# A change to a kernel

A Trainium2 kernel in raw Bass. Each change is traced through the code before it is run; then its result is given, and at the end why.

## The inputs

From the reference program:

~~~python
kernel_name = 'mk_metaformer_d1_conv_nhwc128_9d13c5'
~~~

The reference program's inputs, by name, type and shape:

~~~text
x: float32 [4, 256, 128, 128]
L0_conv_wq: float32 [256, 256]
L0_conv_wk: float32 [256, 256]
L0_conv_wv: float32 [256, 256]
L0_conv_wo: float32 [256, 256]
L0_conv_rq: float32 [16, 16, 128, 128]
L0_conv_rk: float32 [16, 16, 128, 128]
L0_conv_rv: float32 [16, 16, 128, 128]
L0_conv_Gq: float32 [16, 1, 1, 1]
L0_conv_Gk: float32 [16, 1, 1, 1]
L0_conv_Gv1: float32 [16, 1, 1, 1]
L0_conv_Gv2: float32 [16, 1, 1, 1]
L0_ffn_gate_w: float32 [64, 128]
L0_ffn_gate_b: float32 [64]
L0_ffn_weight1: float32 [64, 129, 512]
L0_ffn_weight2: float32 [64, 513, 128]
~~~

## The kernel

This version passes the check below. Parts that the changes do not touch are left out, as marked.

~~~python
from contextlib import ExitStack
import concourse.bass as bass
from concourse import mybir
P = 128
ALU = mybir.AluOpType
ACT = mybir.ActivationFunctionType
BF16 = mybir.dt.bfloat16
F32 = mybir.dt.float32
U32 = mybir.dt.uint32
AX_X = mybir.AxisListType.X
N, C, H, W = 4, 256, 128, 128
NH = 16
HD = C // NH
PIX = H * W
CHALF = C // P
EXPERTS, TOPK, HID = 64, 8, 512
CONV_EPS, TOKEN_EPS = 1e-6, 1e-5
ROOT = float(C) ** -0.25
BANK = 512
class Scope:
    def __init__(self, nc, ctx, phase):
        self.nc, self.ctx, self.phase = nc, ctx, phase
    def sb(self, name, shape, dt=F32):
        return self.ctx.enter_context(self.nc.sbuf_tensor(f"{self.phase}_{name}", shape, dt))
    def ps(self, name, shape, dt=F32):
        return self.ctx.enter_context(self.nc.psum_tensor(f"{self.phase}_{name}", shape, dt))
    def sem(self, name):
        return self.ctx.enter_context(self.nc.semaphore(f"{self.phase}_{name}"))
# ... lines 29 to 49 left out
        rv_loaded = [s.sem(f"rv_loaded{u}") for u in range(2)]
# ... lines 51 to 77 left out
        def _(act):
            with act.Fori(0, NH // 2) as i:
                for u in range(2):
                    act.wait_ge(rv_copied, 4 * (2 * i + u) + 8)
                    act.dma_start(d["rv_t"][bass.ds(2 * i + u, 1)].rearrange("h w x -> (h w) x"),
                                  rv_out[u][:, :, :].rearrange("w j c -> w (j c)")).then_inc(rv_stored[u], 16)
            for u in range(2):
                act.wait_ge(rv_stored[u], 16 * (NH // 2 + 1))
# ... lines 86 to 112 left out
        def _(pool):
            make_identity(pool, ident, ident_zero, ident_ready)
# ... lines 115 to 134 left out
ROWS = 8
CHUNK = ROWS * W
NCHUNK = N * PIX // CHUNK
GROUPS = CHALF * ROWS
class LayerNorm:
    TICKS = 8
# ... lines 141 to 187 left out
def project(nc, d):
    with ExitStack() as ctx:
        s = Scope(nc, ctx, "proj")
        TILES = 8
# ... lines 192 to 204 left out
        v_done, v_read = s.sem("v_done"), s.sem("v_read")
        stored = [s.sem(f"stored{u}") for u in range(2)]
        v_stored = [s.sem(f"v_stored{u}") for u in range(2)]
# ... lines 208 to 228 left out
                def normalise(m, v):
                    dve.wait_ge(x_loaded[v], 16 * m + 32 - 16 * v)
                    ln.mean_of(dve, x[v][:, :, :], m)
                    ln.centre(dve, x[v][:, :, :], m).then_inc(centred, 1)
                    ln.variance(dve, m)
                    dve.wait_ge(v_done, 4 * m + 4)
                    ln.scale(dve, xn[v][:, :, :].rearrange("c a (i w) -> c (a i) w", w=W), m).then_inc(xn_ready, 1)
# ... lines 236 to 254 left out
                def store(m, v):
                    act.wait_ge(qk_read, TILES * m + TILES + 4)
                    act.dma_start(d["qk"][:, bass.ds(m * CHUNK, CHUNK)].rearrange("(t o) x -> o t x", t=4), qk_out[v][:, :, :]).then_inc(stored[v], 16)
                    act.wait_ge(v_read, 4 * m + 8)
                    act.dma_start(d["v_t"][:, :, bass.ds(m * ROWS, ROWS), :].rearrange("h w i c -> w h (i c)"),
                                  v_out[v][:, :, :, :].rearrange("w h i c -> w h (i c)")).then_inc(v_stored[v], 16)
# ... lines 261 to 307 left out
IU = 64
HU = H // IU
UPH = N * HU
UNITS = NH * UPH
G = 4
JG = W // G
JB = BANK // IU
ROUNDS = JG // JB
PR = 8
PIECES = IU // PR
FILLS = IU // 16
QROWS = 32
QUARTERS = IU // QROWS
JT = 4 * JB
TILES_R = JG // JT
STORES_R = W // JT
def attend(nc, d):
    with ExitStack() as ctx:
        s = Scope(nc, ctx, "att")
        rs = s.sb("rs", [P, JG, W])
        gain = s.sb("gain", [P, 1])
        qk = s.sb("qk", [P, IU, JG])
        own_q = [s.sb(f"own_q{b}", [P, QROWS // G, W]) for b in range(2)]
        own_k = [s.sb(f"own_k{b}", [P, QROWS // G, W]) for b in range(2)]
        rv = s.sb("rv", [P, W, HD])
        vt = s.sb("vt", [P, IU, HD])
        scores = [s.sb(f"scores{v}", [P, IU, W]) for v in range(2)]
        att_v = [s.sb(f"att_v{b}", [P, 4, W]) for b in range(2)]
        att_r = s.sb("att_r", [P, IU, JT])
        negmax, total, inverse = ([s.sb(f"{n}{v}", [P, IU]) for v in range(2)] for n in ("negmax", "total", "inverse"))
        ps = s.ps("ps", [P, 8, BANK])
        rs_loaded, gain_loaded, rs_ready, qk_loaded, rv_loaded, v_loaded = (s.sem(n) for n in ("rs_loaded", "gain_loaded", "rs_ready", "qk_loaded", "rv_loaded", "v_loaded"))
        own_loaded = [s.sem(f"own_loaded{b}") for b in range(2)]
        rel_done, own_done, rel_read, added = (s.sem(n) for n in ("rel_done", "own_done", "rel_read", "added"))
        maxed, exped, summed, inverted, normed = (s.sem(n) for n in ("maxed", "exped", "summed", "inverted", "normed"))
        v_done, r_done, v_read, r_read = (s.sem(n) for n in ("v_done", "r_done", "v_read", "r_read"))
        v_stored = [s.sem(f"v_stored{b}") for b in range(2)]
        r_stored = s.sem("r_stored")
        block = ctx.enter_context(nc.Block())
        def steps(eng, step):
            step(0, 0, True, False, False)
            step(1, 1, True, True, False)
            with eng.Fori(1, UNITS // 2) as i:
                for v in range(2):
                    step(2 * i + v, v, True, True)
            step(UNITS, 0, False, True)
        def later(eng, semaphore, value):
            if not (isinstance(value, int) and value <= 0):
                eng.wait_ge(semaphore, value)
        @block.sync
        def _(sp):
            tables = (d["rq"], d["rk"])
            att_v_out = d["att_v"].rearrange("n c (i w) -> n c i w", w=W)
            def load_relative(h, u):
                later(sp, rel_done, ROUNDS * u)
                for g in range(G):
                    for t in range(2):
                        at = slice(32 * g + HD * t, 32 * g + HD * t + HD)
                        sp.dma_start(rs[at, :, :].rearrange("c j w -> c (j w)"),
                                     tables[t][:, bass.ds(h, 1), g * JG:(g + 1) * JG, :].rearrange("c h j w -> (c h) (j w)")).then_inc(rs_loaded, 16)
                        sp.dma_start(gain[at, :], d["gain_t"][t, bass.ds(h, 1)].to_broadcast([HD, 1])).then_inc(gain_loaded, 16)
            def load_qk(h, k, u):
                later(sp, rel_done, ROUNDS * u)
                pixel = (k // HU) * PIX + (k % HU) * IU * W
                for g in range(G):
                    sp.dma_start(qk[32 * g:32 * g + 32, :, :],
                                 d["qk"][bass.ds(h * 32, 32), pixel:pixel + IU * W].rearrange("r (i w) -> r i w", w=W)[:, :, g * JG:(g + 1) * JG]).then_inc(qk_loaded, 16)
            def load_own(h, k, u, q):
                later(sp, own_done, PIECES * u + (q - 1) * (PIECES // QUARTERS))
                pixel = (k // HU) * PIX + (k % HU) * IU * W + q * QROWS * W
                for t, tile in ((0, own_q), (1, own_k)):
                    for g in range(G):
                        rows = d["qk"][bass.ds(h * 32 + t * HD, HD), pixel:pixel + QROWS * W].rearrange("r (a x) -> r a x", a=QROWS // 16)
                        sp.dma_start(tile[q % 2][32 * g:32 * g + HD, :, :].rearrange("r (a i) w -> r a (i w)", i=4),
                                     rows[:, :, 4 * g * W:(4 * g + 4) * W]).then_inc(own_loaded[q % 2], 16)
            def load_v(h, k, u):
                later(sp, v_done, FILLS * u)
                row = (k // HU) * H + (k % HU) * IU
                sp.dma_start(vt[:, :, :].rearrange("w i c -> w (i c)"),
                             d["v_t"][bass.ds(h, 1), :, row:row + IU, :].rearrange("h w i c -> (h w) (i c)")).then_inc(v_loaded, 16)
            def load_rv(h, u):
                later(sp, r_done, FILLS * u)
                sp.dma_start(rv[:, :, :].rearrange("w j c -> w (j c)"), d["rv_t"][bass.ds(h, 1)].rearrange("h w x -> (h w) x")).then_inc(rv_loaded, 16)
            def store_v(h, k, u, b):
                sp.wait_ge(v_read, FILLS * u + b + 1)
                n, row = k // HU, (k % HU) * IU + 16 * b
                for g in range(G):
                    sp.dma_start(att_v_out[n, bass.ds(h * HD, HD), row:row + 16, :].rearrange("c (r g) w -> c r g w", g=G)[:, :, g, :],
                                 att_v[b % 2][32 * g:32 * g + HD, :, :]).then_inc(v_stored[b % 2], 16)
            def store_r(h, k, u, b):
                sp.wait_ge(r_read, FILLS * u + 4 * b + 4)
                n, row = k // HU, (k % HU) * IU
                for g in range(G):
                    sp.dma_start(d["att_r"][n, bass.ds(h * HD, HD), g * TILES_R + b, row:row + IU, :], att_r[32 * g:32 * g + HD, :, :]).then_inc(r_stored, 16)
            def unit(h, k, u, first, last):
                nh, nk = (h, k + 1) if k + 1 < UPH else (h + 1, 0)
                ph, pk = (h, k - 1) if k else (h - 1, UPH - 1)
                if not last:
                    if k == UPH - 1:
                        load_relative(nh, u + 1)
                    load_qk(nh, nk, u + 1)
                for q in range(QUARTERS):
                    if q + 2 < QUARTERS:
                        load_own(h, k, u, q + 2)
                    elif not last:
                        load_own(nh, nk, u + 1, q + 2 - QUARTERS)
                    if not first:
                        for b in range(q * PIECES // QUARTERS, min(FILLS, (q + 1) * PIECES // QUARTERS)):
                            store_v(ph, pk, u - 1, b)
                load_v(h, k, u - 1)
                if not first:
                    for b in range(TILES_R):
                        store_r(ph, pk, u - 1, b)
                if k == 0:
                    load_rv(h, u - 1)
            load_relative(0, 0)
            load_qk(0, 0, 0)
            for q in range(2):
                load_own(0, 0, 0, q)
            for k in range(UPH):
                unit(0, k, k, k == 0, False)
            with sp.Fori(1, NH - 1) as h:
                for k in range(UPH):
                    unit(h, k, UPH * h + k, False, False)
            for k in range(UPH):
                unit(NH - 1, k, UPH * (NH - 1) + k, False, k == UPH - 1)
            for b in range(FILLS):
                store_v(NH - 1, UPH - 1, UNITS - 1, b)
            for b in range(TILES_R):
                store_r(NH - 1, UPH - 1, UNITS - 1, b)
            for b in range(2):
                sp.wait_ge(v_stored[b], 64 * (FILLS // 2) * UNITS)
            sp.wait_ge(r_stored, 64 * TILES_R * UNITS)
        @block.tensor
        def _(pe):
            def relative(u, t):
                if t == 0:
                    pe.wait_ge(rs_ready, u // UPH + 1)
                    pe.wait_ge(qk_loaded, 64 * u + 64)
                    later(pe, added, PIECES * u)
                elif t == 1:
                    later(pe, r_read, FILLS * (u - 1))
                    later(pe, v_read, FILLS * (u - 1))
                else:
                    pe.wait_ge(rel_read, ROUNDS * u + t - 1)
                for jj in range(JB):
                    for g in range(G):
                        last = pe.matmul(ps[:, 4 * (t % 2) + g, jj * IU:(jj + 1) * IU], rs[32 * g:32 * g + 32, t * JB + jj, :],
                                         qk[32 * g:32 * g + 32, :, t * JB + jj], start=True, stop=True, tile_position=(32 * g, 0))
                last.then_inc(rel_done, 1)
            def own_scores(u, p):
                q = p // (PIECES // QUARTERS)
                if p % (PIECES // QUARTERS) == 0:
                    pe.wait_ge(own_loaded[q % 2], 128 * ((QUARTERS // 2) * u + q // 2 + 1))
                if p < 2:
                    pe.wait_ge(rel_read, ROUNDS * u + ROUNDS - 1)
                else:
                    pe.wait_ge(added, PIECES * u + p - 1)
                for r in range(4):
                    for gg in range(2):
                        g = 2 * (p % 2) + gg
                        at = ((p % (PIECES // QUARTERS)) // 2) * 4 + r
                        last = pe.matmul(ps[:, g, r * W:(r + 1) * W], own_k[q % 2][32 * g:32 * g + HD, at, :], own_q[q % 2][32 * g:32 * g + HD, at, :],
                                         start=True, stop=True, tile_position=(32 * g, 0))
                last.then_inc(own_done, 1)
            def sums_with_v(u, v, b):
                if b == 0:
                    pe.wait_ge(v_loaded, 16 * u + 16)
                if b < 4 and isinstance(u, int) and u == UNITS - 1:
                    pe.wait_ge(r_read, FILLS * u)
                elif b < 4:
                    pe.wait_ge(rel_read, ROUNDS * (u + 2))
                else:
                    pe.wait_ge(v_read, FILLS * u + b - 3)
                pe.wait_ge(normed, PIECES * u + 2 * b + 2)
                for r in range(4):
                    for g in range(G):
                        i = 16 * b + 4 * r + g
                        last = pe.matmul(ps[32 * g:32 * g + HD, 4 + b % 4, r * W:(r + 1) * W], vt[:, i, :], scores[v][:, i, :],
                                         start=True, stop=True, tile_position=(0, 32 * g))
                last.then_inc(v_done, 1)
            def sums_with_r(u, v, b):
                if b == 0:
                    pe.wait_ge(rv_loaded, (u // UPH) * 16 + 16)
                    pe.wait_ge(normed, PIECES * u + PIECES)
                if b < 4:
                    pe.wait_ge(v_read, FILLS * u + FILLS - 3 + b)
                else:
                    pe.wait_ge(r_read, FILLS * u + b - 3)
                for jj in range(JB):
                    for g in range(G):
                        last = pe.matmul(ps[32 * g:32 * g + HD, 4 + b % 4, jj * IU:(jj + 1) * IU], rv[:, g * JG + b * JB + jj, :], scores[v][:, :, g * JG + b * JB + jj],
                                         start=True, stop=True, tile_position=(0, 32 * g))
                last.then_inc(r_done, 1)
            def step(u, v, now, before, second=True):
                if now:
                    for t in range(ROUNDS):
                        relative(u, t)
                for p in range(PIECES):
                    if now:
                        own_scores(u, p)
                    if before and 1 <= p <= FILLS:
                        sums_with_v(u - 1, 1 - v, p - 1)
                    if before and p >= FILLS:
                        sums_with_r(u - 1, 1 - v, p - FILLS)
            steps(pe, step)
        @block.scalar
        def _(act):
            def read_relative(u, v, t):
                act.wait_ge(rel_done, ROUNDS * u + t + 1)
                if t == 0:
                    later(act, r_done, FILLS * (u - 1))
                for gg in range(2):
                    last = act.activation(scores[v][:, :, :].rearrange("w i (g j) -> w i g j", g=G)[:, :, 2 * gg:2 * gg + 2, t * JB:(t + 1) * JB],
                                          ps[:, 4 * (t % 2) + 2 * gg:4 * (t % 2) + 2 * gg + 2, :].rearrange("w g (j i) -> w i g j", i=IU), ACT.Copy)
                last.then_inc(rel_read, 1)
            def exp_piece(u, v, p):
                act.wait_ge(maxed, PIECES * u + p + 1)
                for r in range(PR):
                    i = p * PR + r
                    last = act.activation(scores[v][:, i, :], scores[v][:, i, :], ACT.Exp, bias=negmax[v][:, i:i + 1])
                last.then_inc(exped, 1)
            def read_r(u, b):
                act.wait_ge(r_done, FILLS * u + b + 1)
                if b % 4 == 0:
                    later(act, r_stored, 64 * (TILES_R * u + b // 4))
                act.activation(att_r[:, :, (b % 4) * JB:(b % 4 + 1) * JB], ps[:, 4 + b % 4, :].rearrange("p (j i) -> p i j", i=IU), ACT.Copy).then_inc(r_read, 1)
            LATE = 1
            def step(u, v, now, before, second=True):
                for t in range(ROUNDS):
                    if now:
                        read_relative(u, v, t)
                    if before and t == 1:
                        for p in range(PIECES - LATE, PIECES):
                            exp_piece(u - 1, 1 - v, p)
                for p in range(PIECES - LATE):
                    if now:
                        exp_piece(u, v, p)
                    if before and p >= PIECES - FILLS + 1:
                        read_r(u - 1, p - (PIECES - FILLS + 1))
                if before:
                    for b in range(FILLS - LATE - 1, FILLS):
                        read_r(u - 1, b)
            steps(act, step)
        @block.vector
        def _(dve):
            def sums(u, v, p):
                rows = slice(p * PR, (p + 1) * PR)
                dve.wait_ge(exped, PIECES * u + p + 1)
                dve.tensor_reduce(total[v][:, rows], scores[v][:, rows, :], AX_X, ALU.add).then_inc(summed, 1)
                dve.wait_ge(summed, PIECES * u + p + 1)
                dve.reciprocal(inverse[v][:, rows], total[v][:, rows]).then_inc(inverted, 1)
            def read_v(u, b):
                dve.wait_ge(v_done, FILLS * u + b + 1)
                later(dve, v_stored[b % 2], 64 * ((FILLS // 2) * u + b // 2))
                dve.tensor_copy(att_v[b % 2][:, :, :].rearrange("p r w -> p (r w)"), ps[:, 4 + b % 4, :]).then_inc(v_read, 1)
            def add(u, v, p):
                rows = slice(p * PR, (p + 1) * PR)
                dve.wait_ge(own_done, PIECES * u + p + 1)
                if p == 0:
                    dve.wait_ge(rel_read, ROUNDS * u + ROUNDS)
                dve.tensor_tensor(scores[v][:, rows, :], ps[:, 2 * (p % 2):2 * (p % 2) + 2, :].rearrange("w b (i j) -> w (b i) j", j=W), scores[v][:, rows, :], ALU.add).then_inc(added, 1)
            def largest(u, v, p):
                rows = slice(p * PR, (p + 1) * PR)
                dve.wait_ge(added, PIECES * u + p + 1)
                dve.tensor_reduce(negmax[v][:, rows], scores[v][:, rows, :], AX_X, ALU.max, negate=True).then_inc(maxed, 1)
            EARLY = PIECES // 8
            def step(u, v, now, before, second=True):
                for p in range(PIECES):
                    if now:
                        add(u, v, p)
                        if p:
                            largest(u, v, p - 1)
                    if before and 2 <= p < FILLS + 2:
                        read_v(u - 1, p - 2)
                    if now and p >= PIECES - EARLY:
                        sums(u, v, p - (PIECES - EARLY))
                if now:
                    largest(u, v, PIECES - 1)
                    for p in range(EARLY, PIECES):
                        sums(u, v, p)
            steps(dve, step)
        @block.gpsimd
        def _(pool):
            def scale_relative(h):
                pool.wait_ge(rs_loaded, 128 * h + 128)
                pool.wait_ge(gain_loaded, 128 * h + 128)
                pool.tensor_tensor(rs[:, :, :], rs[:, :, :], gain[:, :].unsqueeze(2).broadcast_to([P, JG, W]), ALU.mult).then_inc(rs_ready, 1)
            def normalise(u, v, p):
                rows = slice(p * PR, (p + 1) * PR)
                pool.wait_ge(inverted, PIECES * u + p + 1)
                pool.tensor_tensor(scores[v][:, rows, :], scores[v][:, rows, :], inverse[v][:, rows].unsqueeze(2).broadcast_to([P, PR, W]),
                                   ALU.mult).then_inc(normed, 1)
            def head(h, last):
                for k in range(UPH):
                    for p in range(PIECES):
                        if k == UPH - 1 and p == PIECES // 2 and not last:
                            scale_relative(h + 1)
                        normalise(UPH * h + k, k % 2, p)
            scale_relative(0)
# ... lines 608 to 610 left out
def combine(nc, d):
    with ExitStack() as ctx:
        s = Scope(nc, ctx, "comb")
        PER = H // ROWS
# ... lines 615 to 643 left out
        DMAS = 2 + 2 + 2
        def images(eng, body, after=None):
# ... lines 646 to 678 left out
        def _(pool):
            make_identity(pool, ident, ident_zero, ident_ready)
            pool.sem_inc(att_ready, 4)
            with pool.Fori(0, N * PER // 2) as i:
                for u in range(2):
                    k = 2 * i + u
                    pool.wait_ge(loaded[u], i * 16 * DMAS + 16 * DMAS)
                    pool.wait_ge(y_done, 4 * k + 4)
                    for a in range(CHALF):
                        pool.tensor_tensor(att[u][:, a, :].rearrange("c (i g j) -> c i g j", i=ROWS, g=STORES_R),
                                           sum_v[u][:, a, :].rearrange("c (i g j) -> c i g j", i=ROWS, g=STORES_R),
                                           sum_r[u][:, a].rearrange("c g i j -> c i g j"), ALU.add).then_inc(att_ready, 1)
# ... lines 691 to 807 left out
SLOTS = N * TOPK // 2
COLS = TOPK // 2
TOKENS = N * C * H
SKIP = 2 * TOKENS
def experts(nc, d):
    with ExitStack() as ctx:
        s = Scope(nc, ctx, "exp")
        GE = 8
        HC = HID // P
# ... lines 817 to 835 left out
        rows = s.sb("rows", [P, SLOTS, W])
# ... lines 837 to 841 left out
        earlier = s.sb("earlier", [P, COLS, COLS * P])
# ... lines 843 to 908 left out
        def _(dve):
# ... lines 910 to 986 left out
            GROUPS_E = EXPERTS // GE
# ... lines 988 to 1006 left out
        def _(act):
            act.wait_ge(m["offs"], 3)
            act.activation(expo[:, :, :], off[:, :, :], ACT.Exp).then_inc(m["expd"], 1)
            ln.square(act, m["centred"], 1)
            ln.root(act, 0)
            with act.Fori(0, EXPERTS // GE // 2) as i:
                for u in range(2):
                    act.wait_ge(m["hid_biased"], 2 * i + u + 1)
                    act.activation(hid[u][:, :, :], hid_in[u][:, :, :], ACT.Gelu).then_inc(m["hid_ready"], 1)
# ... lines 1016 to 1065 left out
PHASES = (prepare, project, attend, combine, experts)
def build(nc, d, phases=PHASES):
    def scratch(name, shape, dt=F32):
        d[name] = nc.dram_tensor(name, shape, dt, kind="Internal").ap()
# ... lines 1070 to 1081 left out
_INS = ["x", "L0_conv_wq", "L0_conv_wk", "L0_conv_wv", "L0_conv_wo", "L0_conv_rq", "L0_conv_rk", "L0_conv_rv",
        "L0_conv_Gq", "L0_conv_Gk", "L0_conv_Gv1", "L0_conv_Gv2",
        "L0_ffn_gate_w", "L0_ffn_gate_b", "L0_ffn_weight1", "L0_ffn_weight2"]
def kernel(**inputs):
# ... lines 1086 to 1091 left out
    for name in _INS:
# ... lines 1093 to 1095 left out
        d[short] = nc.dram_tensor(f"in_{name}_dram", a.shape, _mybir.dt.from_np(a.dtype), kind="ExternalInput").ap()
    d["out"] = nc.dram_tensor("out_0_dram", (N, C, H, W), F32, kind="ExternalOutput").ap()
# ... lines 1098 to 1101 left out
~~~

## The check

Each version is built for the chip and then run in the instruction-level simulator with its race detector on. The run must end, and the outputs must be finite and agree with the reference within bounds. A version can fail by a data race, a semaphore race, a deadlock, NaN or inf, wrong values, a read of memory that it has not written, or a refusal by the build. The simulator fills memory that was never written with NaN and refuses most reads of bytes that still belong to an earlier tile.

## Change 1, to the kernel above

~~~diff
--- before.py
+++ after.py
@@ -309,6 +309,7 @@
 HU = H // IU
 UPH = N * HU
 UNITS = NH * UPH
+BUFS = 4
 G = 4
 JG = W // G
 JB = BANK // IU
@@ -316,210 +317,242 @@
 PR = 8
 PIECES = IU // PR
 FILLS = IU // 16
-QROWS = 32
-QUARTERS = IU // QROWS
-JT = 4 * JB
-TILES_R = JG // JT
+HROWS = IU // 2
+JT = JG
 STORES_R = W // JT
 def attend(nc, d):
     with ExitStack() as ctx:
         s = Scope(nc, ctx, "att")
         rs = s.sb("rs", [P, JG, W])
         gain = s.sb("gain", [P, 1])
-        qk = s.sb("qk", [P, IU, JG])
-        own_q = [s.sb(f"own_q{b}", [P, QROWS // G, W]) for b in range(2)]
-        own_k = [s.sb(f"own_k{b}", [P, QROWS // G, W]) for b in range(2)]
+        qk = [s.sb(f"qk{b}", [P, IU, JG]) for b in range(2)]
+        own = [s.sb(f"own{b}", [P, 2, HROWS // G, W]) for b in range(2)]
         rv = s.sb("rv", [P, W, HD])
         vt = s.sb("vt", [P, IU, HD])
-        scores = [s.sb(f"scores{v}", [P, IU, W]) for v in range(2)]
-        att_v = [s.sb(f"att_v{b}", [P, 4, W]) for b in range(2)]
+        scores = [s.sb(f"scores{v}", [P, IU, W]) for v in range(BUFS)]
+        att_v = s.sb("att_v", [P, FILLS, 4, W])
         att_r = s.sb("att_r", [P, IU, JT])
-        negmax, total, inverse = ([s.sb(f"{n}{v}", [P, IU]) for v in range(2)] for n in ("negmax", "total", "inverse"))
+        negmax, total, inverse = ([s.sb(f"{n}{v}", [P, IU]) for v in range(BUFS)] for n in ("negmax", "total", "inverse"))
         ps = s.ps("ps", [P, 8, BANK])
-        rs_loaded, gain_loaded, rs_ready, qk_loaded, rv_loaded, v_loaded = (s.sem(n) for n in ("rs_loaded", "gain_loaded", "rs_ready", "qk_loaded", "rv_loaded", "v_loaded"))
+        rs_loaded = [s.sem(f"rs_loaded{a}") for a in range(2)]
+        rs_ready = [s.sem(f"rs_ready{a}") for a in range(2)]
+        qk_loaded = [s.sem(f"qk_loaded{b}") for b in range(2)]
         own_loaded = [s.sem(f"own_loaded{b}") for b in range(2)]
+        gain_loaded, rv_loaded, v_loaded = (s.sem(n) for n in ("gain_loaded", "rv_loaded", "v_loaded"))
         rel_done, own_done, rel_read, added = (s.sem(n) for n in ("rel_done", "own_done", "rel_read", "added"))
         maxed, exped, summed, inverted, normed = (s.sem(n) for n in ("maxed", "exped", "summed", "inverted", "normed"))
-        v_done, r_done, v_read, r_read = (s.sem(n) for n in ("v_done", "r_done", "v_read", "r_read"))
-        v_stored = [s.sem(f"v_stored{b}") for b in range(2)]
-        r_stored = s.sem("r_stored")
+        v_done, r_done, v_read_act, v_read_dve, r_read = (s.sem(n) for n in ("v_done", "r_done", "v_read_act", "v_read_dve", "r_read"))
+        v_stored, r_stored = s.sem("v_stored"), s.sem("r_stored")
         block = ctx.enter_context(nc.Block())
-        def steps(eng, step):
-            step(0, 0, True, False, False)
-            step(1, 1, True, True, False)
-            with eng.Fori(1, UNITS // 2) as i:
-                for v in range(2):
-                    step(2 * i + v, v, True, True)
-            step(UNITS, 0, False, True)
         def later(eng, semaphore, value):
             if not (isinstance(value, int) and value <= 0):
                 eng.wait_ge(semaphore, value)
+        def units(eng, unit):
+            for u in range(BUFS):
+                unit(u, u, u == 0, False, False)
+            with eng.Fori(1, UNITS // BUFS - 1) as i:
+                for v in range(BUFS):
+                    unit(BUFS * i + v, v, False, False, False)
+            for v in range(BUFS):
+                unit(UNITS - BUFS + v, v, False, v == BUFS - 1, False)
+            unit(UNITS, 0, False, True, True)
         @block.sync
         def _(sp):
             tables = (d["rq"], d["rk"])
             att_v_out = d["att_v"].rearrange("n c (i w) -> n c i w", w=W)
-            def load_relative(h, u):
-                later(sp, rel_done, ROUNDS * u)
+            def load_relative(h, a):
                 for g in range(G):
                     for t in range(2):
                         at = slice(32 * g + HD * t, 32 * g + HD * t + HD)
-                        sp.dma_start(rs[at, :, :].rearrange("c j w -> c (j w)"),
-                                     tables[t][:, bass.ds(h, 1), g * JG:(g + 1) * JG, :].rearrange("c h j w -> (c h) (j w)")).then_inc(rs_loaded, 16)
+                        j = g * JG + a * (JG // 2)
+                        sp.dma_start(rs[at, a * (JG // 2):(a + 1) * (JG // 2), :].rearrange("c j w -> c (j w)"),
+                                     tables[t][:, bass.ds(h, 1), j:j + JG // 2, :].rearrange("c h j w -> (c h) (j w)")).then_inc(rs_loaded[a], 16)
+            def load_gain(h):
+                for g in range(G):
+                    for t in range(2):
+                        at = slice(32 * g + HD * t, 32 * g + HD * t + HD)
                         sp.dma_start(gain[at, :], d["gain_t"][t, bass.ds(h, 1)].to_broadcast([HD, 1])).then_inc(gain_loaded, 16)
-            def load_qk(h, k, u):
-                later(sp, rel_done, ROUNDS * u)
+            def load_qk(h, k):
                 pixel = (k // HU) * PIX + (k % HU) * IU * W
                 for g in range(G):
-                    sp.dma_start(qk[32 * g:32 * g + 32, :, :],
-                                 d["qk"][bass.ds(h * 32, 32), pixel:pixel + IU * W].rearrange("r (i w) -> r i w", w=W)[:, :, g * JG:(g + 1) * JG]).then_inc(qk_loaded, 16)
-            def load_own(h, k, u, q):
-                later(sp, own_done, PIECES * u + (q - 1) * (PIECES // QUARTERS))
-                pixel = (k // HU) * PIX + (k % HU) * IU * W + q * QROWS * W
-                for t, tile in ((0, own_q), (1, own_k)):
+                    sp.dma_start(qk[k % 2][32 * g:32 * g + 32, :, :],
+                                 d["qk"][bass.ds(h * 32, 32), pixel:pixel + IU * W].rearrange("r (i w) -> r i w", w=W)[:, :, g * JG:(g + 1) * JG]).then_inc(qk_loaded[k % 2], 16)
+            def load_own(h, k, half):
+                pixel = (k // HU) * PIX + (k % HU) * IU * W + half * HROWS * W
+                for t in range(2):
                     for g in range(G):
-                        rows = d["qk"][bass.ds(h * 32 + t * HD, HD), pixel:pixel + QROWS * W].rearrange("r (a x) -> r a x", a=QROWS // 16)
-                        sp.dma_start(tile[q % 2][32 * g:32 * g + HD, :, :].rearrange("r (a i) w -> r a (i w)", i=4),
-                                     rows[:, :, 4 * g * W:(4 * g + 4) * W]).then_inc(own_loaded[q % 2], 16)
-            def load_v(h, k, u):
-                later(sp, v_done, FILLS * u)
+                        rows = d["qk"][bass.ds(h * 32 + t * HD, HD), pixel:pixel + HROWS * W].rearrange("r (a x) -> r a x", a=HROWS // 16)
+                        sp.dma_start(own[half][32 * g:32 * g + HD, t, :, :].rearrange("r (a i) w -> r a (i w)", i=4),
+                                     rows[:, :, 4 * g * W:(4 * g + 4) * W]).then_inc(own_loaded[half], 16)
+            def load_v(h, k):
                 row = (k // HU) * H + (k % HU) * IU
                 sp.dma_start(vt[:, :, :].rearrange("w i c -> w (i c)"),
                              d["v_t"][bass.ds(h, 1), :, row:row + IU, :].rearrange("h w i c -> (h w) (i c)")).then_inc(v_loaded, 16)
-            def load_rv(h, u):
-                later(sp, r_done, FILLS * u)
+            def load_rv(h):
                 sp.dma_start(rv[:, :, :].rearrange("w j c -> w (j c)"), d["rv_t"][bass.ds(h, 1)].rearrange("h w x -> (h w) x")).then_inc(rv_loaded, 16)
-            def store_v(h, k, u, b):
-                sp.wait_ge(v_read, FILLS * u + b + 1)
-                n, row = k // HU, (k % HU) * IU + 16 * b
+            def store(h, k, u):
+                n, row = k // HU, (k % HU) * IU
+                sp.wait_ge(v_read_act, 2 * u + 2)
+                sp.wait_ge(v_read_dve, 2 * u + 2)
                 for g in range(G):
-                    sp.dma_start(att_v_out[n, bass.ds(h * HD, HD), row:row + 16, :].rearrange("c (r g) w -> c r g w", g=G)[:, :, g, :],
-                                 att_v[b % 2][32 * g:32 * g + HD, :, :]).then_inc(v_stored[b % 2], 16)
-            def store_r(h, k, u, b):
-                sp.wait_ge(r_read, FILLS * u + 4 * b + 4)
-                n, row = k // HU, (k % HU) * IU
+                    sp.dma_start(att_v_out[n, bass.ds(h * HD, HD), row:row + IU, :].rearrange("c (x g) w -> c x g w", g=G)[:, :, g, :],
+                                 att_v[32 * g:32 * g + HD, :, :, :].rearrange("c b r w -> c (b r) w")).then_inc(v_stored, 16)
+                sp.wait_ge(r_read, FILLS * u + FILLS)
                 for g in range(G):
-                    sp.dma_start(d["att_r"][n, bass.ds(h * HD, HD), g * TILES_R + b, row:row + IU, :], att_r[32 * g:32 * g + HD, :, :]).then_inc(r_stored, 16)
-            def unit(h, k, u, first, last):
-                nh, nk = (h, k + 1) if k + 1 < UPH else (h + 1, 0)
-                ph, pk = (h, k - 1) if k else (h - 1, UPH - 1)
-                if not last:
-                    if k == UPH - 1:
-                        load_relative(nh, u + 1)
-                    load_qk(nh, nk, u + 1)
-                for q in range(QUARTERS):
-                    if q + 2 < QUARTERS:
-                        load_own(h, k, u, q + 2)
-                    elif not last:
-                        load_own(nh, nk, u + 1, q + 2 - QUARTERS)
-                    if not first:
-                        for b in range(q * PIECES // QUARTERS, min(FILLS, (q + 1) * PIECES // QUARTERS)):
-                            store_v(ph, pk, u - 1, b)
-                load_v(h, k, u - 1)
-                if not first:
-                    for b in range(TILES_R):
-                        store_r(ph, pk, u - 1, b)
-                if k == 0:
-                    load_rv(h, u - 1)
-            load_relative(0, 0)
-            load_qk(0, 0, 0)
-            for q in range(2):
-                load_own(0, 0, 0, q)
+                    sp.dma_start(d["att_r"][n, bass.ds(h * HD, HD), g, row:row + IU, :], att_r[32 * g:32 * g + HD, :, :]).then_inc(r_stored, 16)
+            def before(h, k, ago):
+                return (h, k - ago) if k >= ago else (h - 1, k - ago + UPH)
+            def after(h, k, ahead):
+                return (h, k + ahead) if k + ahead < UPH else (h + 1, k + ahead - UPH)
+            def unit(h, k, u, started, left):
+                if started >= 1:
+                    sp.wait_ge(own_done, PIECES * u)
+                    load_own(h, k, 1)
+                if started >= 2:
+                    store(*before(h, k, 2), u - 2)
+                if started >= 1:
+                    ph, pk = before(h, k, 1)
+                    later(sp, v_done, FILLS * (u - 1))
+                    load_v(ph, pk)
+                    if pk == 0:
+                        later(sp, r_done, FILLS * (u - 1))
+                        load_rv(ph)
+                if left >= 2:
+                    sp.wait_ge(rel_done, ROUNDS * u + ROUNDS)
+                    load_qk(*after(h, k, 2))
+                fresh = left >= 2 and k == UPH - 2
+                if fresh:
+                    load_gain(h + 1)
+                    sp.wait_ge(rel_done, ROUNDS * u + ROUNDS + ROUNDS // 2)
+                    load_relative(h + 1, 0)
+                if left >= 1:
+                    sp.wait_ge(own_done, PIECES * u + PIECES // 2)
+                    load_own(*after(h, k, 1), 0)
+                if fresh:
+                    sp.wait_ge(rel_done, ROUNDS * u + 2 * ROUNDS)
+                    load_relative(h + 1, 1)
+            load_gain(0)
+            for a in range(2):
+                load_relative(0, a)
+            for k in range(2):
+                load_qk(0, k)
+            for half in range(2):
+                load_own(0, 0, half)
             for k in range(UPH):
-                unit(0, k, k, k == 0, False)
+                unit(0, k, k, k, 2)
             with sp.Fori(1, NH - 1) as h:
                 for k in range(UPH):
-                    unit(h, k, UPH * h + k, False, False)
+                    unit(h, k, UPH * h + k, 2, 2)
             for k in range(UPH):
-                unit(NH - 1, k, UPH * (NH - 1) + k, False, k == UPH - 1)
-            for b in range(FILLS):
-                store_v(NH - 1, UPH - 1, UNITS - 1, b)
-            for b in range(TILES_R):
-                store_r(NH - 1, UPH - 1, UNITS - 1, b)
-            for b in range(2):
-                sp.wait_ge(v_stored[b], 64 * (FILLS // 2) * UNITS)
-            sp.wait_ge(r_stored, 64 * TILES_R * UNITS)
+                unit(NH - 1, k, UPH * (NH - 1) + k, 2, UPH - 1 - k)
+            store(NH - 1, UPH - 2, UNITS - 2)
+            sp.wait_ge(v_done, FILLS * (UNITS - 1))
+            load_v(NH - 1, UPH - 1)
+            store(NH - 1, UPH - 1, UNITS - 1)
+            sp.wait_ge(v_stored, 64 * UNITS)
+            sp.wait_ge(r_stored, 64 * UNITS)
         @block.tensor
         def _(pe):
-            def relative(u, t):
+            def relative(u, b, t):
                 if t == 0:
-                    pe.wait_ge(rs_ready, u // UPH + 1)
-                    pe.wait_ge(qk_loaded, 64 * u + 64)
-                    later(pe, added, PIECES * u)
-                elif t == 1:
-                    later(pe, r_read, FILLS * (u - 1))
-                    later(pe, v_read, FILLS * (u - 1))
+                    pe.wait_ge(qk_loaded[b], 64 * (u // 2) + 64)
+                    later(pe, r_read, FILLS * (u - 2))
+                    later(pe, v_read_act, 2 * (u - 2))
+                    later(pe, v_read_dve, 2 * (u - 2))
                 else:
-                    pe.wait_ge(rel_read, ROUNDS * u + t - 1)
+                    pe.wait_ge(rel_read, ROUNDS * u + t)
+                if t % (ROUNDS // 2) == 0:
+                    pe.wait_ge(rs_ready[t // (ROUNDS // 2)], u // UPH + 1)
                 for jj in range(JB):
                     for g in range(G):
-                        last = pe.matmul(ps[:, 4 * (t % 2) + g, jj * IU:(jj + 1) * IU], rs[32 * g:32 * g + 32, t * JB + jj, :],
-                                         qk[32 * g:32 * g + 32, :, t * JB + jj], start=True, stop=True, tile_position=(32 * g, 0))
+                        last = pe.matmul(ps[:, 4 + g, jj * IU:(jj + 1) * IU], rs[32 * g:32 * g + 32, t * JB + jj, :],
+                                         qk[b][32 * g:32 * g + 32, :, t * JB + jj], start=True, stop=True, tile_position=(32 * g, 0))
                 last.then_inc(rel_done, 1)
             def own_scores(u, p):
-                q = p // (PIECES // QUARTERS)
-                if p % (PIECES // QUARTERS) == 0:
-                    pe.wait_ge(own_loaded[q % 2], 128 * ((QUARTERS // 2) * u + q // 2 + 1))
-                if p < 2:
-                    pe.wait_ge(rel_read, ROUNDS * u + ROUNDS - 1)
-                else:
-                    pe.wait_ge(added, PIECES * u + p - 1)
+                half, block16 = p // (PIECES // 2), (p % (PIECES // 2)) // 2
+                if p % (PIECES // 2) == 0:
+                    pe.wait_ge(own_loaded[half], 128 * u + 128)
+                later(pe, added, PIECES * u + p - 1)
                 for r in range(4):
                     for gg in range(2):
                         g = 2 * (p % 2) + gg
-                        at = ((p % (PIECES // QUARTERS)) // 2) * 4 + r
-                        last = pe.matmul(ps[:, g, r * W:(r + 1) * W], own_k[q % 2][32 * g:32 * g + HD, at, :], own_q[q % 2][32 * g:32 * g + HD, at, :],
+                        at = block16 * 4 + r
+                        last = pe.matmul(ps[:, g, r * W:(r + 1) * W], own[half][32 * g:32 * g + HD, 1, at, :], own[half][32 * g:32 * g + HD, 0, at, :],
                                          start=True, stop=True, tile_position=(32 * g, 0))
                 last.then_inc(own_done, 1)
-            def sums_with_v(u, v, b):
+            def sums_with_v(u, v, b, bank):
                 if b == 0:
                     pe.wait_ge(v_loaded, 16 * u + 16)
-                if b < 4 and isinstance(u, int) and u == UNITS - 1:
-                    pe.wait_ge(r_read, FILLS * u)
-                elif b < 4:
-                    pe.wait_ge(rel_read, ROUNDS * (u + 2))
-                else:
-                    pe.wait_ge(v_read, FILLS * u + b - 3)
                 pe.wait_ge(normed, PIECES * u + 2 * b + 2)
                 for r in range(4):
                     for g in range(G):
                         i = 16 * b + 4 * r + g
-                        last = pe.matmul(ps[32 * g:32 * g + HD, 4 + b % 4, r * W:(r + 1) * W], vt[:, i, :], scores[v][:, i, :],
+                        last = pe.matmul(ps[32 * g:32 * g + HD, bank, r * W:(r + 1) * W], vt[:, i, :], scores[v][:, i, :],
                                          start=True, stop=True, tile_position=(0, 32 * g))
                 last.then_inc(v_done, 1)
-            def sums_with_r(u, v, b):
+            def sums_with_r(u, v, b, bank):
                 if b == 0:
                     pe.wait_ge(rv_loaded, (u // UPH) * 16 + 16)
                     pe.wait_ge(normed, PIECES * u + PIECES)
-                if b < 4:
-                    pe.wait_ge(v_read, FILLS * u + FILLS - 3 + b)
-                else:
-                    pe.wait_ge(r_read, FILLS * u + b - 3)
                 for jj in range(JB):
                     for g in range(G):
-                        last = pe.matmul(ps[32 * g:32 * g + HD, 4 + b % 4, jj * IU:(jj + 1) * IU], rv[:, g * JG + b * JB + jj, :], scores[v][:, :, g * JG + b * JB + jj],
+                        last = pe.matmul(ps[32 * g:32 * g + HD, bank, jj * IU:(jj + 1) * IU], rv[:, g * JG + b * JB + jj, :], scores[v][:, :, g * JG + b * JB + jj],
                                          start=True, stop=True, tile_position=(0, 32 * g))
                 last.then_inc(r_done, 1)
-            def step(u, v, now, before, second=True):
-                if now:
-                    for t in range(ROUNDS):
-                        relative(u, t)
-                for p in range(PIECES):
-                    if now:
-                        own_scores(u, p)
-                    if before and 1 <= p <= FILLS:
-                        sums_with_v(u - 1, 1 - v, p - 1)
-                    if before and p >= FILLS:
-                        sums_with_r(u - 1, 1 - v, p - FILLS)
-            steps(pe, step)
+            def unit(u, v, first, last, gone):
+                ahead, o = not last, (v + 1) % 2
+                if not gone:
+                    own_scores(u, 0)
+                    if isinstance(u, int) and u < 2:
+                        pe.wait_ge(rel_read, ROUNDS * (u + 1))
+                    if ahead:
+                        relative(u + 1, o, 0)
+                    own_scores(u, 1)
+                    if ahead:
+                        relative(u + 1, o, 1)
+                    own_scores(u, 2)
+                    own_scores(u, 3)
+                    if ahead:
+                        relative(u + 1, o, 2)
+                    own_scores(u, 4)
+                    own_scores(u, 5)
+                    if ahead:
+                        relative(u + 1, o, 3)
+                    own_scores(u, 6)
+                    own_scores(u, 7)
+                if not first:
+                    b = (v - 1) % BUFS
+                    if ahead:
+                        pe.wait_ge(rel_read, ROUNDS * (u + 2))
+                    else:
+                        pe.wait_ge(v_read_act, 2 * (u - 1))
+                        pe.wait_ge(v_read_dve, 2 * (u - 1))
+                        pe.wait_ge(r_read, FILLS * (u - 1))
+                    sums_with_v(u - 1, b, 0, 4)
+                    sums_with_r(u - 1, b, 0, 5)
+                    sums_with_r(u - 1, b, 1, 6)
+                    sums_with_v(u - 1, b, 1, 7)
+                    pe.wait_ge(v_read_act, 2 * (u - 1) + 1)
+                    sums_with_v(u - 1, b, 2, 4)
+                    pe.wait_ge(r_read, FILLS * (u - 1) + 1)
+                    sums_with_r(u - 1, b, 2, 5)
+                    pe.wait_ge(r_read, FILLS * (u - 1) + 2)
+                    sums_with_r(u - 1, b, 3, 6)
+                    pe.wait_ge(v_read_dve, 2 * (u - 1) + 1)
+                    sums_with_v(u - 1, b, 3, 7)
+            for t in range(ROUNDS):
+                relative(0, 0, t)
+            units(pe, unit)
         @block.scalar
         def _(act):
             def read_relative(u, v, t):
                 act.wait_ge(rel_done, ROUNDS * u + t + 1)
                 if t == 0:
-                    later(act, r_done, FILLS * (u - 1))
+                    later(act, r_done, FILLS * (u - BUFS + 1))
+                    later(act, v_done, FILLS * (u - BUFS + 1))
                 for gg in range(2):
                     last = act.activation(scores[v][:, :, :].rearrange("w i (g j) -> w i g j", g=G)[:, :, 2 * gg:2 * gg + 2, t * JB:(t + 1) * JB],
-                                          ps[:, 4 * (t % 2) + 2 * gg:4 * (t % 2) + 2 * gg + 2, :].rearrange("w g (j i) -> w i g j", i=IU), ACT.Copy)
+                                          ps[:, 4 + 2 * gg:4 + 2 * gg + 2, :].rearrange("w g (j i) -> w i g j", i=IU), ACT.Copy)
                 last.then_inc(rel_read, 1)
             def exp_piece(u, v, p):
                 act.wait_ge(maxed, PIECES * u + p + 1)
@@ -527,28 +560,53 @@
                     i = p * PR + r
                     last = act.activation(scores[v][:, i, :], scores[v][:, i, :], ACT.Exp, bias=negmax[v][:, i:i + 1])
                 last.then_inc(exped, 1)
-            def read_r(u, b):
+            def read_v(u, b, bank):
+                act.wait_ge(v_done, FILLS * u + b + 1)
+                if b == 0:
+                    later(act, v_stored, 64 * u)
+                act.activation(att_v[:, b].rearrange("p r w -> p (r w)"), ps[:, bank, :], ACT.Copy).then_inc(v_read_act, 1)
+            def read_r(u, b, bank):
                 act.wait_ge(r_done, FILLS * u + b + 1)
-                if b % 4 == 0:
-                    later(act, r_stored, 64 * (TILES_R * u + b // 4))
-                act.activation(att_r[:, :, (b % 4) * JB:(b % 4 + 1) * JB], ps[:, 4 + b % 4, :].rearrange("p (j i) -> p i j", i=IU), ACT.Copy).then_inc(r_read, 1)
-            LATE = 1
-            def step(u, v, now, before, second=True):
-                for t in range(ROUNDS):
-                    if now:
-                        read_relative(u, v, t)
-                    if before and t == 1:
-                        for p in range(PIECES - LATE, PIECES):
-                            exp_piece(u - 1, 1 - v, p)
-                for p in range(PIECES - LATE):
-                    if now:
-                        exp_piece(u, v, p)
-                    if before and p >= PIECES - FILLS + 1:
-                        read_r(u - 1, p - (PIECES - FILLS + 1))
-                if before:
-                    for b in range(FILLS - LATE - 1, FILLS):
-                        read_r(u - 1, b)
-            steps(act, step)
+                if b == 0:
+                    later(act, r_stored, 64 * u)
+                act.activation(att_r[:, :, b * JB:(b + 1) * JB], ps[:, bank, :].rearrange("p (j i) -> p i j", i=IU), ACT.Copy).then_inc(r_read, 1)
+            def unit(u, v, first, last, gone):
+                b, o = (v - 1) % BUFS, (v + 1) % BUFS
+                if not first:
+                    exp_piece(u - 1, b, 6)
+                if not last:
+                    read_relative(u + 1, o, 0)
+                if not first:
+                    exp_piece(u - 1, b, 7)
+                if not last:
+                    read_relative(u + 1, o, 1)
+                if not gone:
+                    exp_piece(u, v, 0)
+                if not last:
+                    read_relative(u + 1, o, 2)
+                if not gone:
+                    exp_piece(u, v, 1)
+                if not last:
+                    read_relative(u + 1, o, 3)
+                if not gone:
+                    exp_piece(u, v, 2)
+                    exp_piece(u, v, 3)
+                if not first:
+                    read_v(u - 1, 0, 4)
+                    read_r(u - 1, 0, 5)
+                if not gone:
+                    exp_piece(u, v, 4)
+                if not first:
+                    read_r(u - 1, 1, 6)
+                    read_v(u - 1, 2, 4)
+                if not gone:
+                    exp_piece(u, v, 5)
+                if not first:
+                    read_r(u - 1, 2, 5)
+                    read_r(u - 1, 3, 6)
+            for t in range(ROUNDS):
+                read_relative(0, 0, t)
+            units(act, unit)
         @block.vector
         def _(dve):
             def sums(u, v, p):
@@ -557,10 +615,11 @@
                 dve.tensor_reduce(total[v][:, rows], scores[v][:, rows, :], AX_X, ALU.add).then_inc(summed, 1)
                 dve.wait_ge(summed, PIECES * u + p + 1)
                 dve.reciprocal(inverse[v][:, rows], total[v][:, rows]).then_inc(inverted, 1)
-            def read_v(u, b):
+            def read_v(u, b, bank):
                 dve.wait_ge(v_done, FILLS * u + b + 1)
-                later(dve, v_stored[b % 2], 64 * ((FILLS // 2) * u + b // 2))
-                dve.tensor_copy(att_v[b % 2][:, :, :].rearrange("p r w -> p (r w)"), ps[:, 4 + b % 4, :]).then_inc(v_read, 1)
+                if b == 1:
+                    later(dve, v_stored, 64 * u)
+                dve.tensor_copy(att_v[:, b].rearrange("p r w -> p (r w)"), ps[:, bank, :]).then_inc(v_read_dve, 1)
             def add(u, v, p):
                 rows = slice(p * PR, (p + 1) * PR)
                 dve.wait_ge(own_done, PIECES * u + p + 1)
@@ -571,28 +630,54 @@
                 rows = slice(p * PR, (p + 1) * PR)
                 dve.wait_ge(added, PIECES * u + p + 1)
                 dve.tensor_reduce(negmax[v][:, rows], scores[v][:, rows, :], AX_X, ALU.max, negate=True).then_inc(maxed, 1)
-            EARLY = PIECES // 8
-            def step(u, v, now, before, second=True):
-                for p in range(PIECES):
-                    if now:
-                        add(u, v, p)
-                        if p:
-                            largest(u, v, p - 1)
-                    if before and 2 <= p < FILLS + 2:
-                        read_v(u - 1, p - 2)
-                    if now and p >= PIECES - EARLY:
-                        sums(u, v, p - (PIECES - EARLY))
-                if now:
-                    largest(u, v, PIECES - 1)
-                    for p in range(EARLY, PIECES):
-                        sums(u, v, p)
-            steps(dve, step)
+            def unit(u, v, first, last, gone):
+                b = (v - 1) % BUFS
+                if not first:
+                    sums(u - 1, b, 4)
+                if not gone:
+                    add(u, v, 0)
+                    add(u, v, 1)
+                if not first:
+                    sums(u - 1, b, 5)
+                if not gone:
+                    largest(u, v, 0)
+                    add(u, v, 2)
+                if not first:
+                    sums(u - 1, b, 6)
+                if not gone:
+                    add(u, v, 3)
+                    largest(u, v, 1)
+                    add(u, v, 4)
+                if not first:
+                    sums(u - 1, b, 7)
+                if not gone:
+                    add(u, v, 5)
+                    largest(u, v, 2)
+                    sums(u, v, 0)
+                    largest(u, v, 3)
+                    sums(u, v, 1)
+                    largest(u, v, 4)
+                    add(u, v, 6)
+                    add(u, v, 7)
+                    largest(u, v, 5)
+                    largest(u, v, 6)
+                if not first:
+                    read_v(u - 1, 1, 7)
+                if not gone:
+                    sums(u, v, 2)
+                    sums(u, v, 3)
+                if not first:
+                    read_v(u - 1, 3, 7)
+                if not gone:
+                    largest(u, v, 7)
+            units(dve, unit)
         @block.gpsimd
         def _(pool):
-            def scale_relative(h):
-                pool.wait_ge(rs_loaded, 128 * h + 128)
+            def scale_relative(h, a):
+                half = slice(a * (JG // 2), (a + 1) * (JG // 2))
+                pool.wait_ge(rs_loaded[a], 128 * h + 128)
                 pool.wait_ge(gain_loaded, 128 * h + 128)
-                pool.tensor_tensor(rs[:, :, :], rs[:, :, :], gain[:, :].unsqueeze(2).broadcast_to([P, JG, W]), ALU.mult).then_inc(rs_ready, 1)
+                pool.tensor_tensor(rs[:, half, :], rs[:, half, :], gain[:, :].unsqueeze(2).broadcast_to([P, JG // 2, W]), ALU.mult).then_inc(rs_ready[a], 1)
             def normalise(u, v, p):
                 rows = slice(p * PR, (p + 1) * PR)
                 pool.wait_ge(inverted, PIECES * u + p + 1)
@@ -601,10 +686,11 @@
             def head(h, last):
                 for k in range(UPH):
                     for p in range(PIECES):
-                        if k == UPH - 1 and p == PIECES // 2 and not last:
-                            scale_relative(h + 1)
-                        normalise(UPH * h + k, k % 2, p)
-            scale_relative(0)
+                        if k == UPH - 2 and not last and p in (2, 4):
+                            scale_relative(h + 1, p // 2 - 1)
+                        normalise(UPH * h + k, k % BUFS, p)
+            for a in range(2):
+                scale_relative(0, a)
             with pool.Fori(0, NH - 1) as h:
                 head(h, False)
             head(NH - 1, True)
~~~

### Trace

1. The diff, in order.
- Constants: BUFS=4 and HROWS=32 arrive, JT=JG=32, and QROWS, QUARTERS and TILES_R go.
- Tiles: two `qk`, two `own` (q and k together), four `scores` and four of each statistic, and one `att_v` [P,4,4,W].
- Semaphores: `rs_loaded`, `rs_ready` and `qk_loaded` become pairs, `v_read` splits into `v_read_act` and `v_read_dve`, and `v_stored` becomes one.
- `units` replaces `steps`.
- Sync: `rs` loads in halves, and store and load points are rescheduled.
- Tensor: `relative` runs one unit ahead in banks 4-7, own scores use 0-3, and sums use 4-7.
- Scalar: reads relative scores one unit ahead, plus v pieces 0 and 2.
- Vector: new order, v pieces 1 and 3.
- GpSimd: scales `rs` in halves at k=6, p=2 and p=4.

2. Space, bytes per partition. `rs` 16384, `qk` 2x8192, `own` 2x8192: 49152. `rv` 8192 and `vt` 4096: 61440. `scores` 4x32768: 192512. `att_v` 8192 and `att_r` 8192: 208896. Statistics 12x256: 211968, and `gain` 4: 211972. The Trainium skill's SBUF page gives 224 KiB less 16 KiB of descriptor scratch, 212992. About 1020 bytes remain, enough for padding of `gain`. PSUM still takes exactly eight banks.

3. Constants: IU=64, JB=8, ROUNDS=4, PIECES=8, FILLS=4, UPH=8, UNITS=128. The old TILES_R was 1, so `d["att_r"][..., g, row...]` names the old index, and STORES_R stays 4. `units` runs 0..3, then i=1..30 (4..123), then 124..127, then 128 as the drain. GpSimd's `k % BUFS` equals u%4, since UPH divides by 4.

4. Can `qk` be overwritten early? Load u+2 waits `rel_done` 4u+4, so relative(u) has finished. The wait is 64*(u//2)+64: unit 0 wants 64 on semaphore 0, unit 2 wants 128, unit 127 wants 4096 on semaphore 1. Four DMAs give 64 each time, and the next increments come only after the earlier wait was passed. Closed; the parity `(v+1) % 2` fits u+1.

5. `own`: half 1 for u loads after `own_done` 8u, half 0 for u+1 after 8u+4 (pieces 0..3 use half 0). Eight DMAs make 128 per half per unit, matching 128u+128. Unit 0 has both halves preloaded, and `started >= 1` prevents a second load. The slice [.., t, 8, 128] with i=4 gives a=2, like the source. K is index 1 and Q index 0 in both load and matmul.

6. `rs`: half 0 holds j 0..15, rounds 0 and 1. At u=8h+6 its load waits `rel_done` 4u+6, so rounds 0 and 1 of u+1, the head's last unit, are done. Half 1 waits 4u+8. `gain` is reloaded after `rel_done` 4u+4; relative(u) there had already needed `rs_ready[1]` at h+1, hence both scalings of head h. The last head has left=1 at k=6, so no load and no scaling (`not last`).

7. Banks 4-7. relative(u+1,0) waits `r_read` 4(u-1) and both v reads at 2(u-1): every sum through u-2 is out, which are exactly those issued before. Is the preceding relative(u,3) read? For u=0 and 1 `rel_read` 4(u+1) is explicit; for u>=2 the sums in unit u-1 waited for 4(u+1). Later rounds wait 4(u+1)+t. Sums of u-1 wait 4(u+2), so all relative rounds of u+1 are read. Closed.

8. Reuse within the sums: v0→4, r0→5, r1→6, v1→7. Then v2 waits act read 1, r2 waits r_read +1, r3 waits +2, v3 waits dve read 1. Each names the bank's reader. ScalarE reads 4, 5, 6 and VectorE 7, so the two readers do not meet. Units 127 and 128 wait on reads of 2(u-1) and 4(u-1), and relative(127) was covered by unit 126's wait of 512.

9. Banks 0-3: own piece p waits `added` 8u+p-1. For p=0 that is 8u-1, add 6 of the previous unit, last user of banks 0 and 1. p=1 waits 8u, add 7. At u=0 nonpositive counts are skipped on virgin banks. Row group g always writes bank g or 4+g, so the row-tile warning on the PSUM page is not touched.

10. Scores reuse: read_relative(u+1,0) writes the buffer of u-3 and waits `r_done` and `v_done` 4(u-2), covering units 0..u-3. Those matmuls followed `normed`, hence GpSimd, VectorE and exp work on that buffer. `inverse` and `negmax` are covered likewise through add's `rel_read` 4u+4. The drain reads whole banks although sums write 16 of each 32 partitions; relative wrote all 128 partitions and 8x64 columns earlier, so those bytes are initialised.

11. Is there a cycle in a middle unit u? Own 0 and relative(u+1,0) need only unit u-1's work. ScalarE: exp(u-1,6), read 0, exp(u-1,7), read 1, exp(u,0) needs largest 0, which follows sums(u-1,5), exped in unit u-1. Relative 2 follows own 3, needing add 1; relative 3 follows own 5, needing add 3. VectorE before add 4 waits only for exped(u-1,6). Its sums(u,0) and (u,1) need exps behind reads 1 and 2, both available. Own 6 and 7 need adds 4 and 5. No cycle.

12. Tail of that unit: VectorE's read_v 1 waits for v1, needing normed(u-1,7), from sums(u-1,7) already issued, and `v_loaded`. That load follows store(u-2), whose reads ended in unit u-1. v3 waits for v2, r2, r3, hence read_v 0, read_r 0 and read_r 1, behind exp 3 and exp 4; largest 3 and 4 come earlier on VectorE. exp 5 needs largest 5, also before read_v 1. Closed.

13. GpSimd at k=6: half 0 before normalise p=2 needs relative(u+1,1), half 1 before p=4 needs relative(u+1,3). Neither depends on normed(u,2..). Sync reaches both loads after `own_done` 8u, store(u-2) and `own_done` 8u+4. No cycle.

14. Stores: 64 increments each for v and r. ScalarE's b=0 and VectorE's b=1 wait 64u before overwriting, and the next store waits for both reads. Row mapping: i=16b+4r+g equals 4x+g with x=4b+r, agreeing with `(x g)`. `load_rv` at 8h+1 waits r_done 32h, after the old head's last use. The end stores 126, loads v 127 after v_done 508, stores 127, and waits 8192.

15. Operands: the new ScalarE read of PSUM into SBUF is legal, and GpSimd touches only SBUF. Uses of removed constants in the left-out lines cannot be seen.

16. Forecast: no race or cycle was found. The riskiest access is relative(u+1,0) over banks the sums of u-2 used, closed by `later(pe, r_read, FILLS * (u - 2))` and the two v waits. The residual risk is the 1 KiB of spare space.

Verdict before the run: it passes the check (chance of passing: 88 in 100).

### Result

The version passed the check. It also gave the right result on a Trainium2 chip.

## Why change 1 passed

A near version failed with a data race:

~~~text
PsumBankConflict: PSUM bank conflict (core 0): PE WRITE(att_ps) and the earlier Activation READ(att_ps) both use PSUM bank 4, partitions 0-31, and nothing orders them: the earlier instruction is Activation instruction #1071 and engine PE is only synchronized with Activation instructions through #1070.
Prior Instruction I-8434 : ACT Activation wait:S[att_rel_done]>=8 out=[dt.float32@att_scores1_set+24:[[8192, 128], [128, 64], [32, 2], [1, 8]]] in=[dt.float32@att_ps_set+2048:[[4096, 128], [1, 64], [64, 16]], 0, 1, 0] func=ActivationFunctionType.Copy 
[cut]
~~~

From that version to this one:

~~~diff
--- before.py
+++ after.py
@@ -504,6 +504,6 @@
                 if not gone:
                     own_scores(u, 0)
-                    if first:
-                        pe.wait_ge(rel_read, ROUNDS)
+                    if isinstance(u, int) and u < 2:
+                        pe.wait_ge(rel_read, ROUNDS * (u + 1))
                     if ahead:
                         relative(u + 1, o, 0)
~~~

The weak spot is the start of the loop. Unit 1 issues `relative(2, …, 0)`, which overwrites banks 4-7 where ScalarE may still be reading `relative(1, …, 3)`. Round 0 has no `rel_read` wait of its own. Its `later` waits are `FILLS * (u - 2)` = 0 and `2 * (u - 2)` = 0, so they are skipped.

From unit 2 on, the sums issued in the previous unit have already waited for `ROUNDS * (u + 2)`. Unit 1's own wait of 12, for instance, covers the next unit's first write. Unit 0 issues no sums, so unit 1 inherits nothing, and `pe.wait_ge(rel_read, ROUNDS * (u + 1))` supplies 8.

The near version had that wait only under `if first:`, with value 4. Its message fits: Activation #1071 waits `att_rel_done` >= 8, writes `scores1` at offset 24 (t=3) and reads from bank 4. PE is ordered only through #1070. Round 3's wait of 4+3 = 7 reaches only read 2, and own piece 0's wait for `added` 7 reaches `exp_piece(0, 0, 1)`, the eight activations just before read 3, because VectorE's `sums(0, 0, 1)` precedes add 6. The write is likely `relative(2, …, 0)`; the message does not name its instruction.

The rule comes from the message and the PSUM page: two engines on one bank and quadrant need an order between them. The near version on a chip: not run.

The trace in hindsight. The forecast was right. Step 7 decided it: "For u=0 and 1 `rel_read` 4(u+1) is explicit", with the sums covering u>=2.

Step 11 is false at "VectorE before add 4 waits only for exped(u-1,6)". It also waits for exped of pieces 4 and 5, `own_done` up to 8u+4 and `rel_read` 4u+4. These close without a cycle too.

Step 13 is false at "both loads after `own_done` 8u, store(u-2) and `own_done` 8u+4". Half 0 is issued before the 8u+4 wait; only half 1 follows it.

Step 9 is too wide at "Row group g always writes bank g or 4+g". That holds for `own_scores` and `relative`. The sums contract over 128 partitions, so they use all four row groups on each of banks 4-7; the `rel_read` and read waits of steps 7 and 8 keep them apart from `relative`.

The result settles step 2's doubt about padding, which was a guess, and step 15's about removed constants in left-out lines.

To carry over. When a software pipeline runs one unit ahead and a PSUM bank's reuse is ordered by a wait inside the previous unit's optional work, check the first units, where that work is skipped and count-based waits fall to zero.
